# Rebalancing layer-norm centring, attention redistribution and token-norm scheduling across the engines of a hand-synchronised MetaFormer kernel

A Trainium2 kernel in raw Bass, reviewed for correctness before it was run.

## The reference

~~~python
import numpy as np
import jax
import jax.numpy as jnp
def _softmax(x, axis=-1):
    return jax.nn.softmax(x, axis=axis)
def _gelu(x):
    return jax.nn.gelu(x, approximate=True)
def _silu(x):
    return jax.nn.silu(x)
def _sigmoid(x):
    return jax.nn.sigmoid(x)
def _layernorm(x, axis=-1, eps=1e-05):
    m = jnp.mean(x, axis=axis, keepdims=True)
    v = jnp.var(x, axis=axis, keepdims=True)
    return (x - m) / jnp.sqrt(v + eps)
def _scatter_add(tgt, idx, src, axis=0):
    return tgt.at[idx].add(src)
def _segment_sum(src, seg, n):
    return jax.ops.segment_sum(src, seg, n)
kernel_name = 'mk_metaformer_d1_conv_nhwc128_r4_95fa12'
def setup_inputs(seed: int=0):
    np.random.seed(seed)
    _w = jnp.asarray
    def _rec_inputs():
        import jax
        import jax.numpy as jnp
        _gk = jax.random.key(seed)
        x = -0.000125 + 0.9999 * jax.random.normal(jax.random.fold_in(_gk, 1), (16, 32, 32, 32), jnp.float32)
        return x
    x = _rec_inputs()
    def _L0_conv_setup():
        import jax, jax.numpy as jnp
        import numpy as np
        N, C, H, W = (16, 32, 32, 32)
        key = jax.random.key(seed)
        ks = jax.random.split(key, 11)
        u = lambda k, shape: jax.random.uniform(k, shape, jnp.float32, 0.1, 0.9)
        return {'x': jax.random.normal(ks[0], (N, C, H, W), jnp.float32), 'Wq': jax.random.normal(ks[1], (C, C), jnp.float32) / np.float32(np.sqrt(C)), 'Wk': jax.random.normal(ks[2], (C, C), jnp.float32) / np.float32(np.sqrt(C)), 'Wv': jax.random.normal(ks[3], (C, C), jnp.float32) / np.float32(np.sqrt(C)), 'rq': u(ks[4], (C, H, H)), 'rk': u(ks[5], (C, H, H)), 'rv': u(ks[6], (C, H, H)), 'Gq': u(ks[7], (1,)), 'Gk': u(ks[8], (1,)), 'Gv1': u(ks[9], (1,)), 'Gv2': u(ks[10], (1,))}
    _L0_conv_all = _L0_conv_setup()
    _L0_conv_in = {k: v for k, v in _L0_conv_all.items() if k in ('Wq', 'Wk', 'Wv', 'rq', 'rk', 'rv', 'Gq', 'Gk', 'Gv1', 'Gv2')}
    del _L0_conv_all
    def _L0_ffn_setup():
        import jax, jax.numpy as jnp
        import numpy as np
        BN_EPS = 1e-05
        key = jax.random.key(seed)
        k1, k2, k3 = jax.random.split(key, 3)
        B, T, I, H = (16, 512, 32, 32)
        x = jax.random.normal(k1, (B, T, I), dtype=jnp.float32)
        W = jax.random.normal(k2, (H, I), dtype=jnp.float32) * (1.0 / np.sqrt(I))
        V = jnp.linalg.qr(jax.random.normal(k3, (H, H), dtype=jnp.float32))[0]
        gamma = jnp.ones((H,), dtype=jnp.float32)
        beta = jnp.zeros((H,), dtype=jnp.float32)
        return {'x': x, 'W': W, 'V': V, 'gamma': gamma, 'beta': beta}
    _L0_ffn_all = _L0_ffn_setup()
    _L0_ffn_in = {k: v for k, v in _L0_ffn_all.items() if k in ('W', 'V', 'gamma', 'beta')}
    del _L0_ffn_all
    return {'x': x, 'L0_conv_Wq': _L0_conv_in['Wq'], 'L0_conv_Wk': _L0_conv_in['Wk'], 'L0_conv_Wv': _L0_conv_in['Wv'], 'L0_conv_rq': _L0_conv_in['rq'], 'L0_conv_rk': _L0_conv_in['rk'], 'L0_conv_rv': _L0_conv_in['rv'], 'L0_conv_Gq': _L0_conv_in['Gq'], 'L0_conv_Gk': _L0_conv_in['Gk'], 'L0_conv_Gv1': _L0_conv_in['Gv1'], 'L0_conv_Gv2': _L0_conv_in['Gv2'], 'L0_ffn_W': _L0_ffn_in['W'], 'L0_ffn_V': _L0_ffn_in['V'], 'L0_ffn_gamma': _L0_ffn_in['gamma'], 'L0_ffn_beta': _L0_ffn_in['beta']}
def reference(x, L0_conv_Wq, L0_conv_Wk, L0_conv_Wv, L0_conv_rq, L0_conv_rk, L0_conv_rv, L0_conv_Gq, L0_conv_Gk, L0_conv_Gv1, L0_conv_Gv2, L0_ffn_W, L0_ffn_V, L0_ffn_gamma, L0_ffn_beta):
    import jax
    import jax.numpy as jnp
    def _L0_conv_ref(x, Wq, Wk, Wv, rq, rk, rv, Gq, Gk, Gv1, Gv2):
        import jax, jax.numpy as jnp
        import numpy as np
        N, C, H, W = (16, 32, 32, 32)
        d = np.float32(np.sqrt(C))
        q = jnp.einsum('oc,ncij->noij', Wq, x)
        k = jnp.einsum('oc,ncij->noij', Wk, x)
        v = jnp.einsum('oc,ncij->noij', Wv, x)
        qk = jnp.einsum('ncij,nchj->nihj', q, k) / d
        qrq = jnp.einsum('ncij,chi->nihj', q, rq) / d
        krk = jnp.einsum('ncij,chi->nihj', k, rk) / d
        weight = jax.nn.softmax(qk + Gq * qrq + Gk * krk, axis=3)
        out = jnp.einsum('nihj,nchj->ncij', weight, Gv1 * v) + jnp.einsum('nihj,chi->ncij', weight, Gv2 * rv)
        return out
    def _L0_ffn_ref(x, W, V, gamma, beta):
        import jax, jax.numpy as jnp
        import numpy as np
        BN_EPS = 1e-05
        B, T, H = (x.shape[0], x.shape[1], W.shape[0])
        Wx = jnp.einsum('bti,hi->bth', x, W)
        flat = Wx.reshape(B * T, H)
        mean = jnp.mean(flat, axis=0)
        var = jnp.var(flat, axis=0)
        Wx = ((flat - mean) * jax.lax.rsqrt(var + BN_EPS) * gamma + beta).reshape(B, T, H)
        Vt = V.T
        def step(yt, wx_t):
            yt = jax.nn.sigmoid(wx_t + yt @ Vt)
            return (yt, yt)
        y0 = jnp.zeros((B, H), dtype=Wx.dtype)
        _, ys = jax.lax.scan(step, y0, jnp.swapaxes(Wx, 0, 1))
        return jnp.swapaxes(ys, 0, 1)
    def _gn(v, G=32, eps=1e-05):
        B_, H_, W_, C_ = v.shape
        g = v.reshape(B_, H_, W_, G, C_ // G)
        m = jnp.mean(g, axis=(1, 2, 4), keepdims=True)
        s = jnp.var(g, axis=(1, 2, 4), keepdims=True)
        return ((g - m) / jnp.sqrt(s + eps)).reshape(v.shape)
    def _ln_c(v, eps=1e-06):
        m = jnp.mean(v, axis=-1, keepdims=True)
        s = jnp.var(v, axis=-1, keepdims=True)
        return (v - m) / jnp.sqrt(s + eps)
    def _ln_t(v, eps=1e-05):
        m = jnp.mean(v, axis=-1, keepdims=True)
        s = jnp.var(v, axis=-1, keepdims=True)
        return (v - m) / jnp.sqrt(s + eps)
    def _to_tokens(v):
        B_, H_, W_, C_ = v.shape
        return v.reshape(B_, H_ * W_, C_)
    def _from_tokens(t, like):
        return t.reshape(like.shape)
    x = x + _L0_conv_ref(_ln_c(x), L0_conv_Wq, L0_conv_Wk, L0_conv_Wv, L0_conv_rq, L0_conv_rk, L0_conv_rv, L0_conv_Gq, L0_conv_Gk, L0_conv_Gv1, L0_conv_Gv2)
    t = _to_tokens(x)
    t = t + _L0_ffn_ref(_ln_t(t), L0_ffn_W, L0_ffn_V, L0_ffn_gamma, L0_ffn_beta)
    x = _from_tokens(t, x)
    return x
_drawn_inputs = setup_inputs
def setup_inputs(seed=0):
    import zlib
    import numpy as np
    out = dict(_drawn_inputs(seed))
    spreads = {'L0_ffn_gamma': (1.0, 0.6), 'L0_ffn_beta': (0.0, 0.456)}
    factors = {'L0_conv_rq': 3.801, 'L0_conv_rk': 6.431}
    for name, (base, spread) in spreads.items():
        noise = np.random.default_rng([zlib.crc32(name.encode()), seed]).standard_normal(out[name].shape)
        drawn = base * np.exp(spread * noise) if base else spread * noise
        out[name] = jnp.asarray(drawn.astype(out[name].dtype))
    for name, factor in factors.items():
        out[name] = (out[name] * factor).astype(out[name].dtype)
    return out
~~~

## The kernel before

This version passed the check below.

Parts that the change does not touch are left out, as marked.

~~~python
from contextlib import ExitStack
import concourse.bass as bass
from concourse import mybir
P = 128
G = 4
Q = 4
C = 32
COLS = Q * C * C
IMG = C * C
BANK = 512
ROWS = 4
STREAMS = 4
SEG = C // STREAMS
GROUPS = SEG // ROWS
UNITS = 2 * Q
HALF = C // 2
PIECES4 = C // ROWS
CHUNKS = 4
RUN = 2
WARM = 10
ROUNDS = WARM + SEG
SEGMENTS = C * STREAMS
LN_PARTS = [(0, 0, 16), (0, 16, 16), (1, 0, 32), (2, 0, 32), (3, 0, 32)]
ON_DVE = [(0, 3), (1, 1), (1, 3), (2, 1), (2, 3)]
PIECES = [(0, 4), (4, 2), (6, 2)]
STORES = [(0, 0, 4), (2, 4, 4)]
AGREE = 2.0 ** -18
LN1_EPS = 1e-6
LN2_EPS = 1e-5
BN_EPS = 1e-5
ALU = mybir.AluOpType
ACT = mybir.ActivationFunctionType
# ... lines 33 to 35 left out
AX_X = mybir.AxisListType.X
def metaformer_kernel(nc, x, Wq, Wk, Wv, rq, rk, rv, Gq, Gk, Gv1, Gv2, W, V, gamma, beta, out):
# ... lines 38 to 40 left out
    with ExitStack() as ctx:
        def sb(name, shape, dt=F32):
            return ctx.enter_context(nc.sbuf_tensor(name, shape, dt))
        def sem(name):
            return ctx.enter_context(nc.semaphore(name))
# ... lines 46 to 105 left out
        ps = ctx.enter_context(nc.psum_tensor("ps", [P, 8, BANK], F32))
# ... lines 107 to 119 left out
        S = {n: sem(n) for n in names}
        block = ctx.enter_context(nc.Block())
        def bank(k):
            return ps[:, k, :]
        def group(g):
            return slice(C * g, C * (g + 1))
        SCORE_A, SCORE_B = 2, 0
        SIDE = [6, 7]
        R_BANK = 0
        WSUM_BANK = [0, 4]
        WX_BANK = [2, 3]
        def wait_y(eng, q):
            if q in (1, 2):
                eng.wait_ge(S["y_ready_pool"], q)
            else:
                eng.wait_ge(S["y_ready_dve"], {0: 2, 3: 3}[q])
        def in_pairs(t):
            return t.rearrange("p (jp i t) -> p i jp t", i=C, t=RUN)
        def by_pairs(t):
            return t.rearrange("p i (jp t) -> p i jp t", t=RUN)
        def unit(t, k):
            return t[:, k % Q, HALF * (k // Q):HALF * (k // Q + 1), :]
        def by_row(t, k):
            return t[:, HALF * (k // Q):HALF * (k // Q + 1), k % Q, :]
        def side_bank(n):
            return bank(SIDE[n % 2])
        def ln_centre(eng, n, done):
            q, row, k = LN_PARTS[n]
            eng.tensor_tensor(centred[:, q, row:row + k, :], xin[:, q, row:row + k, :],
                              stat[:, 1, q, row:row + k].unsqueeze(2).broadcast_to([P, k, C]),
                              ALU.subtract).then_inc(S[done], 1)
        def ln_scale(eng, n, done):
            q, row, k = LN_PARTS[n]
            eng.tensor_tensor(y[:, q, row:row + k, :], centred[:, q, row:row + k, :],
                              stat[:, 3, q, row:row + k].unsqueeze(2).broadcast_to([P, k, C]),
                              ALU.mult).then_inc(S[done], 1)
        def round_row(t):
            return (t - WARM) % SEG
        def side(t):
            return ((t - WARM) // SEG) % 2
# ... lines 160 to 176 left out
        STORED = 16 * len(STORES) * STREAMS
        FINAL_SIDE = side(WARM - 1)
        WARM_BANK = 0
        SEEDS = []
# ... lines 181 to 184 left out
        SEED_OF = [n for n, (t, k) in enumerate(SEEDS) for _ in range(k)]
# ... lines 186 to 195 left out
        WARM_BANK = rec_bank(SEEDS[1][0], order(SEEDS[1][0])[-1])
        ACT_SEEDED = [(0, r) for r in order(0)[-1:]] + [(1, r) for r in order(SEEDS[1][0])[-1:]]
        DVE_SEEDED = [(n, r) for n in range(len(SEEDS)) for r in order(SEEDS[n][0]) if (n, r) not in ACT_SEEDED]
        def wait_seeded(eng, n, r):
            if (n, r) in ACT_SEEDED:
                eng.wait_ge(S["seeded_act"], ACT_SEEDED.index((n, r)) + 1)
            else:
                eng.wait_ge(S["seeded"], DVE_SEEDED.index((n, r)) + 1)
        def added_on_dve(n, r):
            return (n, order(WARM).index(r)) in ON_DVE
        ADDS = [(n, r) for n in range(len(PIECES)) for r in order(WARM)]
        def wait_added(eng, n, r):
            for own in (True, False):
                before = [k for k, a in enumerate([a for a in ADDS if added_on_dve(*a) == own]) if a[1] == r and a[0] <= n]
                if before:
                    eng.wait_ge(S["added_dve"] if own else S["added_pool"], before[-1] + 1)
        @block.sync
        def _(sp):
            def load_x(n):
                q, row, k = LN_PARTS[n]
                sp.dma_start(xin[:, q, row:row + k, :].rearrange("p i j -> p (i j)"),
                             x_dram[q][:, C * row:C * (row + k)]).then_inc(S[f"x_in{n}"], 16)
            def load_small(k, w, done):
                sp.dma_start(wsmall[:, k, :], bass.AP(w.tensor, 0, [[0, G], [C, C], [1, C]])).then_inc(S[done], 16)
            def load_gate(k, gate, done):
                sp.dma_start(gates[:, k:k + 1], bass.AP(gate.tensor, 0, [[0, P], [1, 1]])).then_inc(S[done], 16)
            def spread_y(q):
                if q < 3:
                    sp.wait_ge(S["y_turned_act"], q + 1)
                else:
                    sp.wait_ge(S["y_turned_pool"], 1)
                sp.wait_ge(S[f"spread_zero{q}"], 2 if q in (0, 3) else 1)
                for g in range(G):
                    sp.dma_start(spread4[group(q), q, g, :], turned_y[q][group(g), :]).then_inc(S[f"y_in{q}"], 16)
            def regroup_u(q):
                sp.wait_ge(S["u_half"], 2 * q + 2)
                for g in range(G):
                    sp.dma_start(v_tile[group(q), IMG * g:IMG * (g + 1)], u_tile[group(g), IMG * q:IMG * (q + 1)]
                                 ).then_inc(S["u_in"], 16)
            def spread_att(k):
                half, q = k // Q, k % Q
                sp.wait_ge(S["weights_turned"], k + 1)
                sp.wait_ge(S["score_b_high"], 1)
                for g in range(G):
                    sp.dma_start(spread4[group(q), q, g, BANK * half:BANK * (half + 1)], rel_tile[group(g), BANK * k:BANK * (k + 1)]
                                 ).then_inc(S[f"att_in{half}"], 16)
            load_x(0)
            load_x(1)
# ... lines 244 to 248 left out
            for k, a in enumerate((rq, rk)):
                sp.dma_start(r_in[group(k), :], a.rearrange("c h i -> c (h i)")).then_inc(S["r_in_s"], 16)
            load_gate(0, Gq, "gates_in")
            load_gate(1, Gk, "gates_in")
            load_small(0, Wv, "w_in")
            load_small(1, W, "w_in")
            load_small(2, V, "w_in")
            load_gate(2, Gv1, "gates2_in")
            load_gate(3, Gv2, "gates2_in")
            spread_y(0)
            regroup_u(0)
            spread_y(1)
            for g in range(G):
                sp.dma_start(rv_in[group(g), :], rv.rearrange("c h i -> c (h i)")).then_inc(S["rv_in"], 16)
            regroup_u(1)
            spread_y(2)
            spread_y(3)
            regroup_u(2)
            for k, a in enumerate((gamma, beta)):
                sp.dma_start(affine[:, k:k + 1], bass.AP(a.tensor, 0, [[0, G], [1, C], [1, 1]])).then_inc(S["affine_in"], 16)
            for k in range(UNITS):
                spread_att(k)
            for n, row, k in STORES:
                for r in order(WARM):
                    wait_added(sp, n, r)
                    rows = slice(SEG * r + row, SEG * r + row + k)
                    sp.dma_start(out_dram[:, :, C * rows.start:C * rows.stop],
                                 result[:, :, rows, :].rearrange("p q i j -> p q (i j)")).then_inc(S["stored"], 16)
            sp.wait_ge(S["flag"], 1)
            repeat = sp.value_load(repeat_flag[0:1, 0:1], min_val=0, max_val=1)
            with sp.If(repeat == 1):
                sp.wait_ge(S["f_turned"], 2 * STREAMS * GROUPS)
                sp.dma_start(out_dram, result[:, :, :, :].rearrange("p q i j -> p q (i j)")).then_inc(S["stored"], 16)
                sp.wait_ge(S["stored"], STORED + 16)
            sp.wait_ge(S["stored"], STORED)
        def turn_back(row, k, r):
            rows = slice(SEG * r + row, SEG * r + row + k)
            at = P * (SEG * r + row)
            return nc.vector.transpose(back[:, at:at + P * k].rearrange("p (q i j) -> p i q j", q=Q, i=k),
                                       states[:, rows, :, :])
        def add_back(eng, row, k, r):
            rows = slice(SEG * r + row, SEG * r + row + k)
            at = P * (SEG * r + row)
            return eng.tensor_tensor(result[:, :, rows, :], back[:, at:at + P * k].rearrange("p (q i j) -> p q i j", q=Q, i=k),
                                     x2[:, :, rows, :], ALU.add)
        @block.gpsimd
        def _(pool):
            nc.gpsimd.memset(nought[:, :], 0.0).then_inc(S["nought_set"], 1)
            nc.gpsimd.memset(ln1_eps[:, :], LN1_EPS).then_inc(S["eps1_set"], 1)
            nc.gpsimd.memset(spread4[:, 0, 2:4, :], 0.0).then_inc(S["spread_zero0"], 1)
            nc.gpsimd.memset(spread4[:, 2, :, :], 0.0).then_inc(S["spread_zero2"], 1)
            nc.gpsimd.memset(spread4[:, 3, 0:2, :], 0.0).then_inc(S["spread_zero3"], 1)
            pool.wait_ge(S["ln_mean"], 3)
            ln_centre(nc.gpsimd, 2, "ln_centred")
            nc.gpsimd.memset(spread4[:, 3, 2:4, :], 0.0).then_inc(S["spread_zero3"], 1)
            pool.wait_ge(S["ln_mean"], 4)
            ln_centre(nc.gpsimd, 3, "ln_centred")
            pool.wait_ge(S["ln_rstd"], 3)
            pool.wait_ge(S["ln_squared"], 3)
            ln_scale(nc.gpsimd, 2, "y_ready_pool")
            pool.wait_ge(S["ln_rstd"], 4)
            pool.wait_ge(S["ln_squared"], 4)
            ln_scale(nc.gpsimd, 3, "y_ready_pool")
            pool.wait_ge(S["ln_rstd"], 5)
            pool.wait_ge(S["ln_centred_dve"], 3)
            pool.wait_ge(S["y_in0"], 16 * G)
            nc.gpsimd.tensor_tensor(in_pairs(turned_y[3]), by_pairs(centred[:, 3, :, :]),
                                    stat[:, 3, 3, :].unsqueeze(2).unsqueeze(3).broadcast_to([P, C, C // RUN, RUN]),
                                    ALU.mult).then_inc(S["y_turned_pool"], 1)
            nc.gpsimd.memset(w_bd[:, :, :], 0.0).then_inc(S["zeros"], 1)
            pool.wait_ge(S["zeros"], 1)
            pool.wait_ge(S["wv_set"], 1)
            for g in range(G):
                nc.gpsimd.tensor_copy(w_bd[group(g), :, group(g)], wturned[group(g), :, :]).then_inc(S["w_set"], 1)
            pool.wait_ge(S["w_set"], G)
            nc.gpsimd.memset(average[:, :, :], 0.0).then_inc(S["zeros"], 1)
            nc.gpsimd.memset(ln2_eps[:, :], LN2_EPS).then_inc(S["eps2_set"], 1)
            nc.gpsimd.memset(bn_eps[:, :], BN_EPS).then_inc(S["bn_eps_set"], 1)
            nc.gpsimd.memset(ones[:, :], 1.0).then_inc(S["ones_set"], 1)
            nc.gpsimd.memset(blank[:, :], 0.0).then_inc(S["blank_set"], 1)
            nc.gpsimd.memset(warm[:, :, :, :, :], 0.0).then_inc(S["warm_zero"], 1)
            pool.wait_ge(S["zeros"], 2)
            for k in range(1 - G, G):
                nc.gpsimd.affine_select(out=average[:, :, :], in_=average[:, :, :], compare_op=ALU.not_equal,
                                        fill=1.0 / G, base=C * k, pattern=[[-C, G], [-1, C]],
                                        channel_multiplier=1).then_inc(S["average_set"], 1)
                pool.wait_ge(S["average_set"], k + G)
            def shift_scores(n):
                pool.wait_ge(S["score_max"], n + 1)
                nc.gpsimd.tensor_tensor(att_m[:, n, :, :], att_m[:, n, :, :],
                                        soft[:, 0, n, :].unsqueeze(2).broadcast_to([P, C, C]),
                                        ALU.subtract).then_inc(S["score_shifted"], 1)
            def weigh(n):
                pool.wait_ge(S["weight_recip"], n + 1)
                nc.gpsimd.tensor_tensor(att_m[:, n, :, :], att_m[:, n, :, :],
                                        soft[:, 1, n, :].unsqueeze(2).broadcast_to([P, C, C]),
                                        ALU.mult).then_inc(S["weights"], 1)
            shift_scores(0)
            shift_scores(1)
            weigh(0)
            weigh(1)
            shift_scores(2)
            shift_scores(3)
            weigh(2)
            weigh(3)
            def centre(k):
                pool.wait_ge(S["t_mean"], k + 1)
                nc.gpsimd.tensor_tensor(unit(x2n, k), unit(x2, k), stat2[:, 1, k, :].unsqueeze(2).broadcast_to([P, HALF, C]),
                                        ALU.subtract).then_inc(S["t_centred"], 1)
            def scale(k):
                pool.wait_ge(S["t_rstd"], k + 1)
                pool.wait_ge(S["t_squared"], k + 1)
                nc.gpsimd.tensor_tensor(unit(x2n, k), unit(x2n, k), stat2[:, 3, k, :].unsqueeze(2).broadcast_to([P, HALF, C]),
                                        ALU.mult).then_inc(S["t_norm"], 1)
            centre(0)
            centre(1)
            scale(0)
            centre(2)
            scale(1)
            centre(3)
            scale(2)
            scale(3)
            centre(4)
            centre(5)
            scale(4)
            centre(6)
            scale(5)
            scale(6)
            for n, r in ADDS:
                if not added_on_dve(n, r):
                    pool.wait_ge(S["turned_back"], ADDS.index((n, r)) + 1)
                    add_back(nc.gpsimd, *PIECES[n], r).then_inc(S["added_pool"], 1)
        @block.scalar
        def _(act):
            act.wait_ge(S["nought_set"], 1)
            nc.scalar.copy(spread4[:, 1, :, :], nought[:, 0:1].unsqueeze(2).broadcast_to([P, G, IMG])
                           ).then_inc(S["spread_zero1"], 1)
            nc.scalar.preload_act_table(ACT.Sqrt)
            def ln_square(n):
                q, row, k = LN_PARTS[n]
                if n < 2:
                    act.wait_ge(S["ln_centred_dve"], n + 1)
                elif n < 4:
                    act.wait_ge(S["ln_centred"], n - 1)
                else:
                    act.wait_ge(S["ln_centred_dve"], 3)
                if n >= 2:
                    act.wait_ge(S["ln_sum2"], n - 1)
# ... lines 397 to 404 left out
            def spread_out(k, at):
                act.wait_ge(S["gates_in"], 32)
                act.wait_ge(S["wqk_in"], 32)
                nc.scalar.activation(spread[group(k), :].rearrange("p (g c) -> p g c", g=G),
                                     wsmall[group(k), at, :].unsqueeze(1).broadcast_to([C, G, C]), ACT.Identity,
                                     scale=gates[group(k), k:k + 1]).then_inc(S["w_spread"], 1)
            def u_half(q, k):
                act.wait_ge(S["u_product"], 2 * q + k + 1)
                nc.scalar.copy(u_tile[:, IMG * q + BANK * k:IMG * q + BANK * (k + 1)], bank(SIDE[k])).then_inc(S["u_half"], 1)
            def rel_out(n):
                rows = slice(ROWS * (n % 4), ROWS * (n % 4 + 1))
# ... lines 416 to 427 left out
            def turn_y(q):
# ... lines 429 to 431 left out
                nc.scalar.copy(in_pairs(turned_y[q]), by_pairs(y[:, q, :, :])).then_inc(S["y_turned_act"], 1)
            def turn_weights(n):
                act.wait_ge(S["weights"], n + 1)
                act.wait_ge(S["score_sum"], n + 1)
                for k in (2 * n, 2 * n + 1):
                    nc.scalar.copy(turned_att[:, k, :, :, :].rearrange("p jp i t -> p i jp t"), by_pairs(att[:, n, k % 2, :, :])
                                   ).then_inc(S["weights_turned"], 1)
            ln_square(0)
            act.wait_ge(S["m_product"], 1)
# ... lines 441 to 471 left out
            for g in range(G):
                act.dma_start(v_tile[group(3), IMG * g:IMG * (g + 1)], u_tile[group(g), IMG * 3:IMG * 4]).then_inc(S["u_in"], 16)
                if g % 2 == 1:
                    rel_out(g // 2)
            rel_out(2)
            rel_out(3)
            rel_out(4)
            rel_out(5)
            rel_out(6)
            rel_out(7)
            act.wait_ge(S["rv_in"], 16 * G)
            nc.scalar.mul(rv_s, rv_in.rearrange("p (h i) -> p i h", h=C), gates[:, 3:4]).then_inc(S["rv_scaled"], 1)
            nc.scalar.preload_act_table(ACT.Exp)
            score_exp(0)
            score_exp(1)
            turn_weights(0)
            turn_weights(1)
            value_out(0)
            value_out(1)
            score_exp(2)
            value_out(2)
            value_out(3)
            score_exp(3)
            value_out(4)
            value_out(5)
            turn_weights(2)
            value_out(6)
            value_out(7)
            turn_weights(3)
            nc.scalar.preload_act_table(ACT.Sqrt)
            def t_square(k):
                if k < UNITS - 1:
                    act.wait_ge(S["t_centred"], k + 1)
                else:
                    act.wait_ge(S["t_centred_dve"], 1)
                if k >= 2:
                    act.wait_ge(S["t_sum2"], k - 1)
                nc.scalar.activation(square[:, k % 2, 0:BANK].rearrange("p (i j) -> p i j", j=C),
                                     unit(x2n, k), ACT.Square).then_inc(S["t_squared"], 1)
            def t_std(k):
                act.wait_ge(S["t_sum2"], k + 1)
                act.wait_ge(S["eps2_set"], 1)
                nc.scalar.activation(stat2[:, 3, k, :], stat2[:, 2, k, :], ACT.Sqrt,
                                     bias=ln2_eps[:, :], scale=1.0 / C).then_inc(S["t_std"], 1)
            def wx_out(k):
                act.wait_ge(S["wx_product"], k + 1)
                nc.scalar.copy(by_row(wx_q, k), bank(WX_BANK[k % 2]).rearrange("p (i c) -> p i c", c=C)).then_inc(S["wx_ready"], 1)
            t_square(0)
            t_square(1)
            t_std(0)
            t_square(2)
            t_std(1)
            t_square(3)
            t_std(2)
            t_std(3)
            wx_out(0)
            wx_out(1)
            t_square(4)
            t_std(4)
            wx_out(2)
            t_square(5)
            t_std(5)
            wx_out(3)
            t_square(6)
            t_square(7)
            t_std(6)
            t_std(7)
            wx_out(4)
            wx_out(5)
            wx_out(6)
            wx_out(7)
            act.wait_ge(S["bn_var"], 1)
            act.wait_ge(S["bn_eps_set"], 1)
            nc.scalar.activation(std, ps[:, 7, 1:2], ACT.Sqrt, bias=bn_eps[:, :]).then_inc(S["bn_std"], 1)
# ... lines 546 to 571 left out
                    for s in range(SEG):
                        for r in range(STREAMS):
                            act.wait_ge(S["f_preact"], n * (SEG * STREAMS) + (STREAMS * s + r + 1))
                            nc.scalar.activation(states[:, SEG * r + s, :, :],
                                                 rec_slot(WARM + s, r).rearrange("p (q c) -> p q c", q=Q),
                                                 ACT.Sigmoid).then_inc(S["f_state"], 1)
        @block.vector
        def _(dve):
            nc.vector.memset(spread4[:, 0, 0:2, :], 0.0).then_inc(S["spread_zero0"], 1)
            def ln_mean(n):
                q, row, k = LN_PARTS[n]
                rows = slice(row, row + k)
                dve.wait_ge(S[f"x_in{n}"], 16)
                nc.vector.tensor_reduce(stat[:, 0, q, rows], xin[:, q, rows, :], AX_X, ALU.add).then_inc(S["ln_sum"], 1)
                dve.wait_ge(S["ln_sum"], n + 1)
                dve.wait_ge(S["nought_set"], 1)
                nc.vector.scalar_tensor_tensor(out=stat[:, 1, q, rows], in0=stat[:, 0, q, rows], scalar=1.0 / C,
                                               in1=nought[:, 0:k], op0=ALU.mult, op1=ALU.add).then_inc(S["ln_mean"], 1)
            def ln_sum2(n):
                q, row, k = LN_PARTS[n]
                dve.wait_ge(S["ln_squared"], n + 1)
                nc.vector.tensor_reduce(stat[:, 2, q, row:row + k],
                                        square[:, n % 2, 0:C * k].rearrange("p (i j) -> p i j", j=C),
                                        AX_X, ALU.add).then_inc(S["ln_sum2"], 1)
            def ln_rstd(n):
                q, row, k = LN_PARTS[n]
                dve.wait_ge(S["ln_std"], n + 1)
                nc.vector.reciprocal(stat[:, 3, q, row:row + k], stat[:, 3, q, row:row + k]).then_inc(S["ln_rstd"], 1)
            def ln_out(n):
                dve.wait_ge(S["ln_rstd"], n + 1)
                ln_scale(nc.vector, n, "y_ready_dve")
            ln_mean(0)
            dve.wait_ge(S["ln_mean"], 1)
            ln_centre(nc.vector, 0, "ln_centred_dve")
            ln_mean(1)
            dve.wait_ge(S["ln_mean"], 2)
            ln_centre(nc.vector, 1, "ln_centred_dve")
            ln_mean(2)
            ln_sum2(0)
            ln_sum2(1)
            ln_rstd(0)
            ln_out(0)
            ln_rstd(1)
            ln_out(1)
            ln_mean(3)
            ln_sum2(2)
            ln_rstd(2)
            dve.wait_ge(S["w_in"], 16 * 3)
            nc.vector.transpose(wturned[:, :, :], wsmall[:, 0:3, :]).then_inc(S["turned"], 1)
            ln_mean(4)
            dve.wait_ge(S["ln_mean"], 5)
            ln_centre(nc.vector, 4, "ln_centred_dve")
            ln_sum2(3)
            ln_rstd(3)
            ln_sum2(4)
            ln_rstd(4)
            ln_out(4)
            dve.wait_ge(S["rv_scaled"], 1)
            nc.vector.transpose(rv_t[:, :, :], rv_s).then_inc(S["rv_set"], 1)
            def score_max(n):
                first = SCORE_A if n < 2 else SCORE_B
                if n < 2:
                    dve.wait_ge(S["score_a"], 1)
                else:
                    dve.wait_ge(S["score_b_low"], 1)
                    dve.wait_ge(S["score_b_high"], 1)
                dve.wait_ge(S["rel_ready"], PIECES4)
                qs = slice(2 * (n % 2), 2 * (n % 2) + 2)
                nc.vector.tensor_tensor(att[:, n, :, :, :],
                                        ps[:, first:first + 4, :].rearrange("p b (j q i) -> p q i (b j)", q=Q, i=HALF)[:, qs],
                                        rel_x[:, n, :, :, :], ALU.add).then_inc(S["score_sum"], 1)
                dve.wait_ge(S["score_sum"], n + 1)
                nc.vector.tensor_reduce(soft[:, 0, n, :], att_m[:, n, :, :], AX_X, ALU.max).then_inc(S["score_max"], 1)
            def weight_sum(n):
                dve.wait_ge(S["score_exp"], n + 1)
                nc.vector.tensor_reduce(soft[:, 1, n, :], att_m[:, n, :, :], AX_X, ALU.add).then_inc(S["weight_sum"], 1)
                dve.wait_ge(S["weight_sum"], n + 1)
                nc.vector.reciprocal(soft[:, 1, n, :], soft[:, 1, n, :]).then_inc(S["weight_recip"], 1)
            def relv_out(n):
                rows = slice(ROWS * n, ROWS * (n + 1))
                dve.wait_ge(S["relv_product"], n + 1)
                nc.vector.tensor_tensor(x2[:, :, rows, :], side_bank(n).rearrange("p (i q j) -> p q i j", i=ROWS, q=Q),
                                        xin[:, :, rows, :], ALU.add).then_inc(S["relv_ready"], 1)
            score_max(0)
            score_max(1)
            weight_sum(0)
            weight_sum(1)
            score_max(2)
            score_max(3)
            weight_sum(2)
            relv_out(0)
            relv_out(1)
            weight_sum(3)
            relv_out(2)
            relv_out(3)
            relv_out(4)
            relv_out(5)
            relv_out(6)
            relv_out(7)
            def residual(k):
                half, q = k // Q, k % Q
                dve.wait_ge(S["relv_ready"], 4 * (half + 1))
                dve.wait_ge(S["wsum_product"], half + 1)
                first = WSUM_BANK[half]
                nc.vector.tensor_tensor(unit(x2, k),
                                        ps[:, first:first + 4, :].rearrange("p b (j q i) -> p q i (b j)", q=Q, i=HALF)[:, q],
                                        unit(x2, k), ALU.add).then_inc(S["x2_ready"], 1)
                dve.wait_ge(S["x2_ready"], k + 1)
                nc.vector.tensor_reduce(stat2[:, 0, k, :], unit(x2, k), AX_X, ALU.add).then_inc(S["t_sum"], 1)
                dve.wait_ge(S["t_sum"], k + 1)
                nc.vector.scalar_tensor_tensor(out=stat2[:, 1, k, :], in0=stat2[:, 0, k, :], scalar=1.0 / C,
                                               in1=nought[:, 0:HALF], op0=ALU.mult, op1=ALU.add).then_inc(S["t_mean"], 1)
                if k == UNITS - 1:
                    dve.wait_ge(S["t_mean"], k + 1)
                    nc.vector.tensor_tensor(unit(x2n, k), unit(x2, k),
                                            stat2[:, 1, k, :].unsqueeze(2).broadcast_to([P, HALF, C]),
                                            ALU.subtract).then_inc(S["t_centred_dve"], 1)
            def t_sum2(k):
                dve.wait_ge(S["t_squared"], k + 1)
                nc.vector.tensor_reduce(stat2[:, 2, k, :], square[:, k % 2, 0:BANK].rearrange("p (m j) -> p m j", j=C),
                                        AX_X, ALU.add).then_inc(S["t_sum2"], 1)
            def t_rstd(k):
                dve.wait_ge(S["t_std"], k + 1)
                nc.vector.reciprocal(stat2[:, 3, k, :], stat2[:, 3, k, :]).then_inc(S["t_rstd"], 1)
                if k == UNITS - 1:
                    dve.wait_ge(S["t_rstd"], k + 1)
                    dve.wait_ge(S["t_squared"], k + 1)
                    nc.vector.tensor_tensor(unit(x2n, k), unit(x2n, k),
                                            stat2[:, 3, k, :].unsqueeze(2).broadcast_to([P, HALF, C]),
                                            ALU.mult).then_inc(S["t_norm_dve"], 1)
            def t_turn(k):
                if k < UNITS - 1:
                    dve.wait_ge(S["t_norm"], k + 1)
                else:
                    dve.wait_ge(S["t_norm_dve"], 1)
                nc.vector.transpose(by_row(tokens, k), unit(x2n, k)).then_inc(S["t_turned"], 1)
            def bn_part(k):
                dve.wait_ge(S["wx_ready"], k + 1)
                nc.vector.bn_stats(bn[:, k, :], by_row(wx_q, k)).then_inc(S["bn_part"], 1)
            residual(0)
            residual(1)
            residual(2)
            t_sum2(0)
            residual(3)
            t_rstd(0)
            t_sum2(1)
            t_rstd(1)
            t_sum2(2)
            t_turn(0)
            t_rstd(2)
            t_sum2(3)
            t_rstd(3)
            t_turn(1)
            residual(4)
            t_turn(2)
            residual(5)
            t_turn(3)
            bn_part(0)
            residual(6)
            t_sum2(4)
            bn_part(1)
            t_rstd(4)
            residual(7)
            t_sum2(5)
            t_rstd(5)
            bn_part(2)
            t_turn(4)
            t_sum2(6)
            t_rstd(6)
            t_sum2(7)
            t_turn(5)
            bn_part(3)
            t_rstd(7)
            t_turn(6)
            t_turn(7)
            bn_part(4)
            bn_part(5)
            bn_part(6)
            bn_part(7)
            gmean, gvar, off, spr, negmean = (bnv[:, k:k + 1] for k in range(5))
            dve.wait_ge(S["bn_part"], UNITS)
            nc.vector.bn_aggr(bnv[:, 0:2], bn[:, :, :]).then_inc(S["bn_group"], 1)
            dve.wait_ge(S["bn_mean"], 1)
            nc.vector.tensor_tensor(off, gmean, ps[:, 7, 0:1], ALU.subtract).then_inc(S["bn_off"], 1)
            nc.vector.tensor_scalar(negmean, ps[:, 7, 0:1], -1.0, None, ALU.mult).then_inc(S["bn_mean_s"], 1)
            dve.wait_ge(S["bn_off"], 1)
            nc.vector.scalar_tensor_tensor(out=spr, in0=off, scalar=off, in1=gvar, op0=ALU.mult,
                                           op1=ALU.add).then_inc(S["bn_spread"], 1)
            dve.wait_ge(S["bn_std"], 1)
            dve.wait_ge(S["affine_in"], 32)
            nc.vector.reciprocal(std, std).then_inc(S["bn_rstd"], 1)
            dve.wait_ge(S["bn_rstd"], 1)
            nc.vector.tensor_tensor(scl, std, affine[:, 0:1], ALU.mult).then_inc(S["bn_scale"], 1)
            dve.wait_ge(S["bn_scale"], 1)
            dve.wait_ge(S["bn_mean_s"], 1)
            nc.vector.scalar_tensor_tensor(out=shift, in0=scl, scalar=negmean, in1=affine[:, 1:2], op0=ALU.mult,
                                           op1=ALU.add).then_inc(S["bn_shift"], 1)
            dve.wait_ge(S["bn_shift"], 1)
            def seed(n, r):
# ... lines 771 to 793 left out
            nc.vector.tensor_tensor(diff[:, 0, :].rearrange("p (r q c) -> p r q c", r=STREAMS, q=Q),
                                    states[:, SEG - 1::SEG, :, :], warm[:, FINAL_SIDE, :, :, 1:C + 1],
                                    ALU.subtract).then_inc(S["diff_d"], 1)
            dve.wait_ge(S["diff_d"], 1)
            nc.vector.tensor_tensor_reduce(diff[:, 1, :], diff[:, 0, :], diff[:, 0, :], 1.0, 0.0,
# ... lines 799 to 806 left out
            with dve.If(repeat == 1):
                PASS = SEG * STREAMS
# ... lines 809 to 824 left out
        def _(pe):
# ... lines 826 to 887 left out
            def relative_values(n):
                half, row = n // 4, ROWS * (n % 4)
                pe.wait_ge(S["weights"], 2 * half + 2)
                if n < 2:
                    pe.wait_ge(S["value_ready"], PIECES4 - 1 + n)
                else:
                    pe.wait_ge(S["relv_ready"], n - 1)
# ... lines 895 to 899 left out
                ins.then_inc(S["relv_product"], 1)
            def weighted_sums(half, rows):
                first = WSUM_BANK[half]
                for j in rows:
# ... lines 904 to 933 left out
            pe.wait_ge(S["u_in"], 16 * G * Q)
            scores(0, range(C)).then_inc(S["score_a"], 1)
            scores(1, range(HALF)).then_inc(S["score_b_low"], 1)
            pe.wait_ge(S["score_sum"], 2)
            scores(1, range(HALF, C)).then_inc(S["score_b_high"], 1)
            pe.wait_ge(S["w_set"], G)
            for n in range(PIECES4):
                project_values(n)
            pe.wait_ge(S["rv_set"], 1)
            for n in range(4):
                relative_values(n)
            pe.wait_ge(S["score_sum"], CHUNKS)
            pe.wait_ge(S["att_in0"], 16 * Q * G)
            weighted_sums(0, range(C)).then_inc(S["wsum_product"], 1)
            for n in range(4, PIECES4):
                relative_values(n)
            pe.wait_ge(S["att_in1"], 16 * Q * G)
            weighted_sums(1, range(0, HALF))
            pe.wait_ge(S["relv_ready"], PIECES4)
            weighted_sums(1, range(HALF, C)).then_inc(S["wsum_product"], 1)
            def blank_banks(ks):
                for k in ks:
                    ins = nc.tensor.matmul(bank(k), blank[:, 0:P], blank[:, :], start=True, stop=True)
                return ins
            project_wx(0)
# ... lines 959 to 962 left out
            project_wx(3)
            pe.wait_ge(S["x2_ready"], UNITS)
            blank_banks([4, 5, 6, 7])
            project_wx(4)
# ... lines 967 to 1005 left out
_INS = ["x", "L0_conv_Wq", "L0_conv_Wk", "L0_conv_Wv", "L0_conv_rq", "L0_conv_rk", "L0_conv_rv", "L0_conv_Gq",
        "L0_conv_Gk", "L0_conv_Gv1", "L0_conv_Gv2", "L0_ffn_W", "L0_ffn_V", "L0_ffn_gamma", "L0_ffn_beta"]
_OUTS = [((16, 32, 32, 32), "float32")]
def kernel(**inputs):
# ... lines 1010 to 1015 left out
    for name in _INS:
        a = _np.ascontiguousarray(inputs[name])
        arrays[f"in_{name}_dram"] = a
        args.append(nc.dram_tensor(f"in_{name}_dram", a.shape, _mybir.dt.from_np(a.dtype), kind="ExternalInput").ap())
    for i, (shape, dtype) in enumerate(_OUTS):
        dt = _mybir.dt.from_np(_np.dtype(dtype))
        args.append(nc.dram_tensor(f"out_{i}_dram", shape, dt, kind="ExternalOutput").ap())
# ... lines 1023 to 1027 left out
~~~

## The change

The change takes work off the Vector engine and shortens its waits. The layer-norm means are folded into one fused centring instruction on Vector, or computed on GpSimd next to the subtraction that uses them. Two of the eight attention redistributions move from the SP DMA queue to the Activation queue, and the `rv` load moves behind the more urgent transfers. The per-engine orders of score, value, relative-value and second-norm steps are rearranged so that each engine has ready work while others finish theirs.

~~~diff
--- before.py
+++ after.py
@@ -142,13 +142,8 @@
         def by_row(t, k):
             return t[:, HALF * (k // Q):HALF * (k // Q + 1), k % Q, :]
         def side_bank(n):
             return bank(SIDE[n % 2])
-        def ln_centre(eng, n, done):
-            q, row, k = LN_PARTS[n]
-            eng.tensor_tensor(centred[:, q, row:row + k, :], xin[:, q, row:row + k, :],
-                              stat[:, 1, q, row:row + k].unsqueeze(2).broadcast_to([P, k, C]),
-                              ALU.subtract).then_inc(S[done], 1)
         def ln_scale(eng, n, done):
             q, row, k = LN_PARTS[n]
             eng.tensor_tensor(y[:, q, row:row + k, :], centred[:, q, row:row + k, :],
                               stat[:, 3, q, row:row + k].unsqueeze(2).broadcast_to([P, k, C]),
@@ -257,17 +252,17 @@
             load_gate(3, Gv2, "gates2_in")
             spread_y(0)
             regroup_u(0)
             spread_y(1)
-            for g in range(G):
-                sp.dma_start(rv_in[group(g), :], rv.rearrange("c h i -> c (h i)")).then_inc(S["rv_in"], 16)
             regroup_u(1)
             spread_y(2)
             spread_y(3)
             regroup_u(2)
+            for g in range(G):
+                sp.dma_start(rv_in[group(g), :], rv.rearrange("c h i -> c (h i)")).then_inc(S["rv_in"], 16)
             for k, a in enumerate((gamma, beta)):
                 sp.dma_start(affine[:, k:k + 1], bass.AP(a.tensor, 0, [[0, G], [1, C], [1, 1]])).then_inc(S["affine_in"], 16)
-            for k in range(UNITS):
+            for k in (0, 1, 2, 3, 4, 6):
                 spread_att(k)
             for n, row, k in STORES:
                 for r in order(WARM):
                     wait_added(sp, n, r)
@@ -297,13 +292,18 @@
             nc.gpsimd.memset(ln1_eps[:, :], LN1_EPS).then_inc(S["eps1_set"], 1)
             nc.gpsimd.memset(spread4[:, 0, 2:4, :], 0.0).then_inc(S["spread_zero0"], 1)
             nc.gpsimd.memset(spread4[:, 2, :, :], 0.0).then_inc(S["spread_zero2"], 1)
             nc.gpsimd.memset(spread4[:, 3, 0:2, :], 0.0).then_inc(S["spread_zero3"], 1)
-            pool.wait_ge(S["ln_mean"], 3)
-            ln_centre(nc.gpsimd, 2, "ln_centred")
+            def ln_centre(n):
+                q = LN_PARTS[n][0]
+                pool.wait_ge(S["ln_sum"], n + 1)
+                nc.gpsimd.tensor_scalar(stat[:, 1, q, :], stat[:, 0, q, :], 1.0 / C, None, ALU.mult).then_inc(S["ln_mean"], 1)
+                pool.wait_ge(S["ln_mean"], q)
+                nc.gpsimd.tensor_tensor(centred[:, q, :, :], xin[:, q, :, :], stat[:, 1, q, :].unsqueeze(2).broadcast_to([P, C, C]),
+                                        ALU.subtract).then_inc(S["ln_centred"], 1)
+            ln_centre(2)
             nc.gpsimd.memset(spread4[:, 3, 2:4, :], 0.0).then_inc(S["spread_zero3"], 1)
-            pool.wait_ge(S["ln_mean"], 4)
-            ln_centre(nc.gpsimd, 3, "ln_centred")
+            ln_centre(3)
             pool.wait_ge(S["ln_rstd"], 3)
             pool.wait_ge(S["ln_squared"], 3)
             ln_scale(nc.gpsimd, 2, "y_ready_pool")
             pool.wait_ge(S["ln_rstd"], 4)
@@ -351,8 +351,10 @@
             shift_scores(3)
             weigh(2)
             weigh(3)
             def centre(k):
+                pool.wait_ge(S["t_sum"], k + 1)
+                nc.gpsimd.tensor_scalar(stat2[:, 1, k, :], stat2[:, 0, k, :], 1.0 / C, None, ALU.mult).then_inc(S["t_mean"], 1)
                 pool.wait_ge(S["t_mean"], k + 1)
                 nc.gpsimd.tensor_tensor(unit(x2n, k), unit(x2, k), stat2[:, 1, k, :].unsqueeze(2).broadcast_to([P, HALF, C]),
                                         ALU.subtract).then_inc(S["t_centred"], 1)
             def scale(k):
@@ -361,12 +363,12 @@
                 nc.gpsimd.tensor_tensor(unit(x2n, k), unit(x2n, k), stat2[:, 3, k, :].unsqueeze(2).broadcast_to([P, HALF, C]),
                                         ALU.mult).then_inc(S["t_norm"], 1)
             centre(0)
             centre(1)
+            centre(2)
+            centre(3)
             scale(0)
-            centre(2)
             scale(1)
-            centre(3)
             scale(2)
             scale(3)
             centre(4)
             centre(5)
@@ -481,24 +483,33 @@
             rel_out(7)
             act.wait_ge(S["rv_in"], 16 * G)
             nc.scalar.mul(rv_s, rv_in.rearrange("p (h i) -> p i h", h=C), gates[:, 3:4]).then_inc(S["rv_scaled"], 1)
             nc.scalar.preload_act_table(ACT.Exp)
+            def spread_att(k):
+                half, q = k // Q, k % Q
+                act.wait_ge(S["weights_turned"], k + 1)
+                act.wait_ge(S["score_b_high"], 1)
+                for g in range(G):
+                    act.dma_start(spread4[group(q), q, g, BANK * half:BANK * (half + 1)], rel_tile[group(g), BANK * k:BANK * (k + 1)]
+                                  ).then_inc(S[f"att_in{half}"], 16)
             score_exp(0)
             score_exp(1)
-            turn_weights(0)
-            turn_weights(1)
             value_out(0)
             value_out(1)
-            score_exp(2)
+            turn_weights(0)
             value_out(2)
             value_out(3)
+            turn_weights(1)
+            value_out(4)
+            score_exp(2)
+            value_out(5)
+            value_out(6)
             score_exp(3)
-            value_out(4)
-            value_out(5)
+            value_out(7)
             turn_weights(2)
-            value_out(6)
-            value_out(7)
+            spread_att(5)
             turn_weights(3)
+            spread_att(7)
             nc.scalar.preload_act_table(ACT.Sqrt)
             def t_square(k):
                 if k < UNITS - 1:
                     act.wait_ge(S["t_centred"], k + 1)
@@ -523,18 +534,18 @@
             t_std(1)
             t_square(3)
             t_std(2)
             t_std(3)
+            t_square(4)
+            t_square(5)
+            t_std(4)
             wx_out(0)
+            t_square(6)
             wx_out(1)
-            t_square(4)
-            t_std(4)
+            t_std(5)
             wx_out(2)
-            t_square(5)
-            t_std(5)
+            t_square(7)
             wx_out(3)
-            t_square(6)
-            t_square(7)
             t_std(6)
             t_std(7)
             wx_out(4)
             wx_out(5)
@@ -577,17 +588,20 @@
                                                  ACT.Sigmoid).then_inc(S["f_state"], 1)
         @block.vector
         def _(dve):
             nc.vector.memset(spread4[:, 0, 0:2, :], 0.0).then_inc(S["spread_zero0"], 1)
-            def ln_mean(n):
+            def ln_sum(n):
                 q, row, k = LN_PARTS[n]
                 rows = slice(row, row + k)
                 dve.wait_ge(S[f"x_in{n}"], 16)
                 nc.vector.tensor_reduce(stat[:, 0, q, rows], xin[:, q, rows, :], AX_X, ALU.add).then_inc(S["ln_sum"], 1)
+            def ln_centre(n):
+                q, row, k = LN_PARTS[n]
+                rows = slice(row, row + k)
                 dve.wait_ge(S["ln_sum"], n + 1)
-                dve.wait_ge(S["nought_set"], 1)
-                nc.vector.scalar_tensor_tensor(out=stat[:, 1, q, rows], in0=stat[:, 0, q, rows], scalar=1.0 / C,
-                                               in1=nought[:, 0:k], op0=ALU.mult, op1=ALU.add).then_inc(S["ln_mean"], 1)
+                nc.vector.scalar_tensor_tensor(out=centred[:, q, rows, :],
+                                               in0=stat[:, 0, q, rows].unsqueeze(2).broadcast_to([P, k, C]), scalar=-1.0 / C,
+                                               in1=xin[:, q, rows, :], op0=ALU.mult, op1=ALU.add).then_inc(S["ln_centred_dve"], 1)
             def ln_sum2(n):
                 q, row, k = LN_PARTS[n]
                 dve.wait_ge(S["ln_squared"], n + 1)
                 nc.vector.tensor_reduce(stat[:, 2, q, row:row + k],
@@ -599,37 +613,34 @@
                 nc.vector.reciprocal(stat[:, 3, q, row:row + k], stat[:, 3, q, row:row + k]).then_inc(S["ln_rstd"], 1)
             def ln_out(n):
                 dve.wait_ge(S["ln_rstd"], n + 1)
                 ln_scale(nc.vector, n, "y_ready_dve")
-            ln_mean(0)
-            dve.wait_ge(S["ln_mean"], 1)
-            ln_centre(nc.vector, 0, "ln_centred_dve")
-            ln_mean(1)
-            dve.wait_ge(S["ln_mean"], 2)
-            ln_centre(nc.vector, 1, "ln_centred_dve")
-            ln_mean(2)
+            ln_sum(0)
+            ln_centre(0)
+            ln_sum(1)
+            ln_centre(1)
+            ln_sum(2)
             ln_sum2(0)
             ln_sum2(1)
             ln_rstd(0)
             ln_out(0)
             ln_rstd(1)
             ln_out(1)
-            ln_mean(3)
+            ln_sum(3)
             ln_sum2(2)
             ln_rstd(2)
             dve.wait_ge(S["w_in"], 16 * 3)
             nc.vector.transpose(wturned[:, :, :], wsmall[:, 0:3, :]).then_inc(S["turned"], 1)
-            ln_mean(4)
-            dve.wait_ge(S["ln_mean"], 5)
-            ln_centre(nc.vector, 4, "ln_centred_dve")
+            ln_sum(4)
+            ln_centre(4)
             ln_sum2(3)
             ln_rstd(3)
             ln_sum2(4)
             ln_rstd(4)
             ln_out(4)
             dve.wait_ge(S["rv_scaled"], 1)
             nc.vector.transpose(rv_t[:, :, :], rv_s).then_inc(S["rv_set"], 1)
-            def score_max(n):
+            def score_add(n):
                 first = SCORE_A if n < 2 else SCORE_B
                 if n < 2:
                     dve.wait_ge(S["score_a"], 1)
                 else:
@@ -639,8 +650,9 @@
                 qs = slice(2 * (n % 2), 2 * (n % 2) + 2)
                 nc.vector.tensor_tensor(att[:, n, :, :, :],
                                         ps[:, first:first + 4, :].rearrange("p b (j q i) -> p q i (b j)", q=Q, i=HALF)[:, qs],
                                         rel_x[:, n, :, :, :], ALU.add).then_inc(S["score_sum"], 1)
+            def score_max(n):
                 dve.wait_ge(S["score_sum"], n + 1)
                 nc.vector.tensor_reduce(soft[:, 0, n, :], att_m[:, n, :, :], AX_X, ALU.max).then_inc(S["score_max"], 1)
             def weight_sum(n):
                 dve.wait_ge(S["score_exp"], n + 1)
@@ -651,24 +663,22 @@
                 rows = slice(ROWS * n, ROWS * (n + 1))
                 dve.wait_ge(S["relv_product"], n + 1)
                 nc.vector.tensor_tensor(x2[:, :, rows, :], side_bank(n).rearrange("p (i q j) -> p q i j", i=ROWS, q=Q),
                                         xin[:, :, rows, :], ALU.add).then_inc(S["relv_ready"], 1)
+            score_add(0)
             score_max(0)
+            score_add(1)
             score_max(1)
             weight_sum(0)
+            score_add(2)
             weight_sum(1)
             score_max(2)
+            score_add(3)
             score_max(3)
             weight_sum(2)
-            relv_out(0)
-            relv_out(1)
             weight_sum(3)
-            relv_out(2)
-            relv_out(3)
-            relv_out(4)
-            relv_out(5)
-            relv_out(6)
-            relv_out(7)
+            for n in range(PIECES4):
+                relv_out(n)
             def residual(k):
                 half, q = k // Q, k % Q
                 dve.wait_ge(S["relv_ready"], 4 * (half + 1))
                 dve.wait_ge(S["wsum_product"], half + 1)
@@ -677,16 +687,13 @@
                                         ps[:, first:first + 4, :].rearrange("p b (j q i) -> p q i (b j)", q=Q, i=HALF)[:, q],
                                         unit(x2, k), ALU.add).then_inc(S["x2_ready"], 1)
                 dve.wait_ge(S["x2_ready"], k + 1)
                 nc.vector.tensor_reduce(stat2[:, 0, k, :], unit(x2, k), AX_X, ALU.add).then_inc(S["t_sum"], 1)
-                dve.wait_ge(S["t_sum"], k + 1)
-                nc.vector.scalar_tensor_tensor(out=stat2[:, 1, k, :], in0=stat2[:, 0, k, :], scalar=1.0 / C,
-                                               in1=nought[:, 0:HALF], op0=ALU.mult, op1=ALU.add).then_inc(S["t_mean"], 1)
                 if k == UNITS - 1:
-                    dve.wait_ge(S["t_mean"], k + 1)
-                    nc.vector.tensor_tensor(unit(x2n, k), unit(x2, k),
-                                            stat2[:, 1, k, :].unsqueeze(2).broadcast_to([P, HALF, C]),
-                                            ALU.subtract).then_inc(S["t_centred_dve"], 1)
+                    dve.wait_ge(S["t_sum"], k + 1)
+                    nc.vector.scalar_tensor_tensor(out=unit(x2n, k), in0=stat2[:, 0, k, :].unsqueeze(2).broadcast_to([P, HALF, C]),
+                                                   scalar=-1.0 / C, in1=unit(x2, k), op0=ALU.mult, op1=ALU.add
+                                                   ).then_inc(S["t_centred_dve"], 1)
             def t_sum2(k):
                 dve.wait_ge(S["t_squared"], k + 1)
                 nc.vector.tensor_reduce(stat2[:, 2, k, :], square[:, k % 2, 0:BANK].rearrange("p (m j) -> p m j", j=C),
                                         AX_X, ALU.add).then_inc(S["t_sum2"], 1)
@@ -710,39 +717,39 @@
                 nc.vector.bn_stats(bn[:, k, :], by_row(wx_q, k)).then_inc(S["bn_part"], 1)
             residual(0)
             residual(1)
             residual(2)
+            residual(3)
             t_sum2(0)
-            residual(3)
+            t_sum2(1)
             t_rstd(0)
-            t_sum2(1)
+            t_sum2(2)
             t_rstd(1)
-            t_sum2(2)
+            t_sum2(3)
+            t_rstd(2)
+            t_rstd(3)
+            residual(4)
+            residual(5)
             t_turn(0)
-            t_rstd(2)
-            t_sum2(3)
-            t_rstd(3)
             t_turn(1)
-            residual(4)
+            t_sum2(4)
             t_turn(2)
-            residual(5)
+            t_rstd(4)
+            t_sum2(5)
             t_turn(3)
+            t_rstd(5)
+            residual(6)
+            residual(7)
             bn_part(0)
-            residual(6)
-            t_sum2(4)
+            t_sum2(6)
             bn_part(1)
-            t_rstd(4)
-            residual(7)
-            t_sum2(5)
-            t_rstd(5)
-            bn_part(2)
-            t_turn(4)
-            t_sum2(6)
             t_rstd(6)
             t_sum2(7)
+            t_turn(4)
+            t_rstd(7)
+            bn_part(2)
             t_turn(5)
             bn_part(3)
-            t_rstd(7)
             t_turn(6)
             t_turn(7)
             bn_part(4)
             bn_part(5)
@@ -939,15 +946,13 @@
             pe.wait_ge(S["w_set"], G)
             for n in range(PIECES4):
                 project_values(n)
             pe.wait_ge(S["rv_set"], 1)
-            for n in range(4):
+            for n in range(PIECES4):
                 relative_values(n)
             pe.wait_ge(S["score_sum"], CHUNKS)
             pe.wait_ge(S["att_in0"], 16 * Q * G)
             weighted_sums(0, range(C)).then_inc(S["wsum_product"], 1)
-            for n in range(4, PIECES4):
-                relative_values(n)
             pe.wait_ge(S["att_in1"], 16 * Q * G)
             weighted_sums(1, range(0, HALF))
             pe.wait_ge(S["relv_ready"], PIECES4)
             weighted_sums(1, range(HALF, C)).then_inc(S["wsum_product"], 1)
~~~

## The check

The check is the build for the chip, then a run in the instruction-level simulator with its race detector on. The run must end, and the outputs must be finite and agree with the reference within bounds. The ways it can end:

A. it passes
B. a data race: two accesses to the same memory (SBUF, PSUM or DRAM) that nothing orders, a PSUM bank conflict among them
C. a semaphore race: a wait that different increments can meet, or an increment or clear that is not ordered with a wait and can change what the wait sees
D. deadlock or hang: instructions wait on each other for ever, whether the build finds the cycle, the simulator stops, or the run times out
E. NaN or inf turns up in an output or on the way
F. wrong values: finite, but they differ from the reference by more than the check allows
G. a read of memory that was never written or still holds another tile's data, or an access out of bounds
H. the build refuses the kernel: no space, an operand or instruction that the hardware rules do not allow, or a check of the builder such as low-precision accumulation
I. the chip stops the program with an error

## The review, before the run

All semaphores are manual, and each engine runs its list in program order. The largest risk is the new interleaving of four lists.

**First layer norm: safe.**
- Pool's `ln_centre(2)` and `ln_centre(3)` wait for `ln_sum` 3 and 4, which DVE raises in order.
- `ln_mean` now counts only Pool's two increments, and `pool.wait_ge(S["ln_mean"], q)` asks for 1 and 2.
- DVE's fused form waits for `ln_sum` n+1 and computes x − sum/C. `ln_centred_dve` still reaches 3.
- `xin` is ordered through DVE's `x_in` wait.

**`rv` load: safe.** It now follows `regroup_u(2)`, which needs `u_half` 6. ACT finishes all `u_half` work before its `rv_in` wait.

**Attention redistribution: safe.**
- `att_in1` still receives 4·4·16 = 256, now from two queues, and PE waits for the full 256.
- ACT's `spread_att(5)` and `spread_att(7)` wait for `weights_turned` 6 and 8, both already issued by ACT itself.
- Both keep the `score_b_high` wait that protects `spread4`.

**Scores and values: safe.**
- `score_sum` is raised in order 0..3, and PE's wait for 2 precedes its overwrite of banks 2 and 3.
- All `relative_values` now run before `weighted_sums(0)`. They need `weights` 4 and `relv_ready`, and neither depends on the weighted sums.
- Banks 6 and 7 are released by `relv_ready` 8.

**Second norm, units 0 to 4: progresses.**
- Pool's `centre(0..3)` needs only `t_sum` 4.
- DVE reaches `t_rstd(3)`, then `residual(4)` and `residual(5)`, so `t_sum` is 6.
- Pool does `scale(0..3)`, `centre(4)` and `centre(5)`, so `t_centred` is 6.
- ACT does `t_square(4)`, `t_square(5)` and, after DVE's `t_sum2(4)`, `t_std(4)`, so `t_std` is 5.
- DVE passes `t_rstd(4)`, `t_sum2(5)` and `t_turn(3)`. Pool passes `scale(4)`.

**Second norm, units 5 and 6: the least trusted place.** The lists then read as follows.
- DVE: `t_rstd(5)`, `residual(6)`, `residual(7)`
- ACT: `wx_out(0)`, `t_square(6)`, `wx_out(1)`, `t_std(5)`
- Pool: `centre(6)`, `scale(5)`, `scale(6)`

The waits with numbers:
1. DVE in `t_rstd(5)` runs `dve.wait_ge(S["t_std"], k + 1)`, that is `t_std` ≥ 6. The count is 5, and the sixth increment comes from ACT's `t_std(5)`.
2. ACT reaches `t_std(5)` only after `t_square(6)`, which runs `act.wait_ge(S["t_centred"], k + 1)`, that is ≥ 7. The count is 6, and the seventh comes from Pool's `centre(6)`.
3. Pool in `centre(6)` runs `pool.wait_ge(S["t_sum"], k + 1)`, that is ≥ 7. The count is 6, and the seventh comes from DVE's `residual(6)`.
4. `residual(6)` stands behind `t_rstd(5)` in DVE's list.

This is a closed cycle DVE → ACT → Pool → DVE. No other visible code raises `t_std`, `t_centred` or `t_sum`. PE cannot break it, because after `project_wx(3)` it waits for `x2_ready` 8, which also needs `residual(6)`.

The old order had no such cycle. DVE ran `residual(6)` before `t_sum2(4)`, and ACT ran `t_std(5)` before `t_square(6)`. Either half of the old arrangement would be enough: `residual(6)` ahead of `t_rstd(5)`, or `t_std(5)` ahead of `t_square(6)`.

**Square buffers: safe.** `t_square(k)` waits for `t_sum2` k−1 before reusing its half of `square`.

**Build and numerics: little risk.** The new `tensor_scalar` on Pool and the stride-0 `in0` of `scalar_tensor_tensor` are ordinary SBUF forms starting at partition 0. Multiplying by ±1/C with C = 32 is exact.

Chances: A 2%, B 2%, C 1%, D 92%, E 0.5%, F 0.5%, G 0.5%, H 1%, I 0.5%.

Forecast: D

## The result

The version deadlocked.

~~~text
DeadlockException: Deadlock detected!
simulate(): machine quiescent with 20 timeline(s) still parked — deadlock:
  core 0 I-1015: parked on SemWait { wait: SyncWait { sync_type: semaphore, id: 180, ant_name: Some("t_std"), wait_mode: sem_ge_imm, wait_value: Some(6), wait_reg: None }, receive_overhead_ns: 7 }
  core 0 I-1017: parked on DeviceAcquire { device: Engine { engine: DVE, component: WAIT_STAGE }, role: OTHER, parts: DeviceParts { mask: 65535, mode: 0 } }
  core 0 I-150: parked on SemWait { wait: SyncWait { sync_type: semaphore, id: 206, ant_name: Some("added_pool"), wait_mode: sem_ge_imm, wait_value: Some(1), wait_reg: None }, receive_overhead_ns: 0 }
  core 0 I-2237: parked on DeviceAcquire { device: Engine { engine: PE, component: WAIT_STAGE }, role: OTHER, parts: DeviceParts { mask: 65535, mode: 0 } }
  core 0 I-2237: parked on SemWait { wait: SyncWait { sync_type: semaphore, id: 186, ant_name: Some("wx_ready"), wait_mode: sem_ge_imm, wait_value: Some(2), wait_reg: None }, receive_overhead_ns: 29 }
  core 0 I-2239: parked on DeviceAcquire { device: Engine { engine: PE, component: WAIT_STAGE }, role: OTHER, parts: DeviceParts { mask: 65535, mode: 0 } }
  core 0 I-2240: parked on DeviceAcquire { device: Engine { engine: PE, component: WAIT_STAGE }, role: OTHER, parts: DeviceParts { mask: 65535, mode: 0 } }
  core 0 I-2241: parked on DeviceAcquire { device: Engine { engine: PE, component: WAIT_STAGE }, role: OTHER, parts: DeviceParts { mask: 65535, mode: 0 } }
  core 0 I-2242: parked on DeviceAcquire { device: Engine { engine: PE, component: WAIT_STAGE }, role: OTHER, parts: DeviceParts { mask: 65535, mode: 0 } }
  core 0 I-2244: parked on DeviceAcquire { device: Engine { engine: PE, component: WAIT_STAGE }, role: OTHER, parts: DeviceParts { mask: 65535, mode: 0 } }
  core 0 I-309: parked on SemWait { wait: SyncWait { sync_type: semaphore, id: 175, ant_name: Some("t_sum"), wait_mode: sem_ge_imm, wait_value: Some(7), wait_reg: None }, receive_overhead_ns: 35 }
  core 0 I-311: parked on DeviceAcquire { device: Engine { engine: Pool, component: WAIT_STAGE }, role: OTHER, parts: DeviceParts { mask: 65535, mode: 0 } }
  core 0 I-313: parked on DeviceAcquire { device: Engine { engine: Pool, component: WAIT_STAGE }, role: OTHER, parts: DeviceParts { mask: 65535, mode: 0 } }
  core 0 I-517: parked on SemWait { wait: SyncWait { sync_type: semaphore, id: 177, ant_name: Some("t_centred"), wait_mode: sem_ge_imm, wait_value: Some(7), wait_reg: None }, receive_overhead_ns: 4 }
  Core 0: PL waits for DVE, DVE waits for ACT, ACT waits for PL.
[cut]
~~~

## The repair

A later version passed the same check. Against the failing version:

~~~diff
--- before.py
+++ after.py
@@ -533,21 +533,21 @@
             t_square(2)
             t_std(1)
             t_square(3)
             t_std(2)
             t_std(3)
             t_square(4)
             t_square(5)
             t_std(4)
             wx_out(0)
+            t_std(5)
+            wx_out(1)
             t_square(6)
-            wx_out(1)
-            t_std(5)
             wx_out(2)
             t_square(7)
             wx_out(3)
             t_std(6)
             t_std(7)
             wx_out(4)
             wx_out(5)
             wx_out(6)
             wx_out(7)
~~~

## Why

The fault is a cycle of waits through three engines around units 5 and 6 of the second norm. No single wait is wrong. The change reordered the DVE and ACT lists, and Pool's `centre(6)`, whose place after `scale(4)` is unchanged, closes the loop.

Code order of the lists, waiter and holder:

- **DVE:** `t_rstd(5)`, then `residual(6)`. `t_rstd(5)` runs `dve.wait_ge(S["t_std"], k + 1)`, which is 6. `residual(6)` makes the seventh `t_sum` increment and stands behind it.
- **ACT:** `wx_out(0)`, `t_square(6)`, `wx_out(1)`, `t_std(5)`. `t_square(6)` runs `act.wait_ge(S["t_centred"], k + 1)`, which is 7. `t_std(5)` makes the sixth `t_std` increment and stands behind it.
- **Pool:** `centre(5)`, `scale(4)`, `centre(6)`. `centre(6)` runs `pool.wait_ge(S["t_sum"], k + 1)`, which is 7. The same call would then make the seventh `t_centred` increment.

When all three arrive, `t_std` is 5, because the last square root done is `t_std(4)`. `t_sum` is 6, because the last residual done is `residual(5)`. `t_centred` is 6, because the last centring done is `centre(5)`. So DVE waits for ACT, ACT for Pool, and Pool for DVE.

The message shows the same three numbers: `t_std` at `wait_value: Some(6)`, `t_centred` at `Some(7)` and `t_sum` at `Some(7)`. The last line before the cut reads "PL waits for DVE, DVE waits for ACT, ACT waits for PL."

The other semaphore waits shown follow from this. One instruction waits for `wx_ready` 2, an increment made by `wx_out(1)`, which stands behind `t_square(6)` on ACT. SP's wait on `added_pool` belongs to the final stores and lies far downstream.

The version before the change had no such cycle. ACT ran `t_std(5)` before `t_square(6)`, and DVE ran `residual(6)` before `t_sum2(4)`, hence before `t_rstd(5)`. The change inverted both pairs.

The repair moves `t_std(5)` ahead of `t_square(6)`, and that is what cures it. `t_std(5)` needs `t_sum2` 6, which DVE raises in `t_sum2(5)`, before `t_rstd(5)`. The sixth `t_std` increment then arrives, DVE goes on to `residual(6)`, `t_sum` reaches 7, Pool centres unit 6, and `t_square(6)` can run. This is a real cure: the ring of waits is gone, and no wait was removed or weakened.

The repair also moves `wx_out(1)` ahead of `t_square(6)`. By the visible lines the cycle does not need that move: with `t_std(5)` alone moved, `t_square(6)` would become ready and `wx_out(1)` would follow it. That variant is not run. Putting `residual(6)` ahead of `t_rstd(5)` on DVE should also break the ring; not run.

The repair leaves the rest of the change alone: the fused first-norm centring, the moved `rv` load, the two attention transfers on the ACT queue and the score order. The repaired version passed with them in place, so on their own they do not make the check fail, and none of them touches `t_std`, `t_sum` or `t_centred`. The new DVE order also stayed, although it is half of the ring. How fast the repaired order is, no run shows.

## On a chip

A chip would hang here as well: the engines have separate instruction streams that meet only at semaphores, and the Trainium skill's page "Debugging Trainium Hangs" lists an unsatisfiable set of semaphore waits as a cause of kernel hangs. The run would be expected to end in an execution timeout; this rests on that page and on the code, not on a chip run.

## The review in hindsight

The forecast was right, and so was the cause. The deciding step was writing the three lists side by side for units 5 and 6 and comparing each wait's number with the count already reached: `t_std` 5 against 6, `t_centred` 6 against 7, `t_sum` 6 against 7. The message repeats all three targets. Of the two remedies the review offered, the repair took `t_std(5)` ahead of `t_square(6)`.

One detail was incomplete. The review held that PE cannot help "because after `project_wx(3)` it waits for `x2_ready` 8". The run shows an instruction parked on `wx_ready` 2 with several more held at PE's wait stage, so PE seems to have stopped before that point. The body of `project_wx` is left out, so the exact wait could not be read. The conclusion stands, since `wx_out(1)` is behind the same blocked `t_square(6)`.

## What to carry to other kernels

When the instruction orders of several engines change together, write the new lists side by side and, at each wait, compare the target with the increments that stand earlier in the other lists. Three individually correct waits deadlock when the increment that each engine owes the next lies behind its own blocked wait. Look hardest where work for a later unit was moved ahead of an earlier unit's step on one engine, while another engine needs that earlier step before it starts the later unit. One repair is to restore one earlier-unit step to its place and leave the waits as they are; then check the new order in the same way.
